# A change to a kernel

A Trainium2 kernel in raw Bass. Each change is traced through the code before it is run; then its result is given, and at the end why.

## The inputs

The reference program's inputs, by name, type and shape:

~~~text
x: float32 [2, 1024, 256]
cond_2048: float32 [2, 512]
cond_1024: float32 [2, 256]
mask_BxS_ik0: int32 [2, 1024]
mask_BxS_ff1: float32 [2, 1024]
L0_cond_ln_g: float32 [256]
L0_cond_ln_b: float32 [256]
L0_cond_ada_w: float32 [768, 512]
L0_cond_ada_b: float32 [768]
L0_cond_in_proj_w: float32 [1024, 256]
L0_cond_conv_w: float32 [512, 4]
L0_cond_conv_b: float32 [512]
L0_cond_x_proj_w: float32 [96, 512]
L0_cond_dt_proj_w: float32 [512, 64]
L0_cond_dt_proj_b: float32 [512]
L0_cond_A_log: float32 [512, 16]
L0_cond_D_param: float32 [512]
L0_cond_out_proj_w: float32 [256, 512]
L1_cond_norm1_g: float32 [256]
L1_cond_norm1_b: float32 [256]
L1_cond_norm2_g: float32 [256]
L1_cond_norm2_b: float32 [256]
L1_cond_Wx: float32 [512, 256]
L1_cond_bx: float32 [512]
L1_cond_Wz: float32 [512, 256]
L1_cond_bz: float32 [512]
L1_cond_Wf: float32 [256, 512]
L1_cond_bf: float32 [256]
L1_cond_Wada: float32 [768, 512]
L1_cond_bada: float32 [768]
L1_cond_Wc1: float32 [512, 512]
L1_cond_bc1: float32 [512]
L1_cond_Wc2: float32 [512, 512]
L1_cond_bc2: float32 [512]
L1_cond_Wdbc1: float32 [96, 512]
L1_cond_Wdt1: float32 [512, 64]
L1_cond_bdt1: float32 [512]
L1_cond_Alog1: float32 [512, 16]
L1_cond_Dp1: float32 [512]
L1_cond_Wdbc2: float32 [96, 512]
L1_cond_Wdt2: float32 [512, 64]
L1_cond_bdt2: float32 [512]
L1_cond_Alog2: float32 [512, 16]
L1_cond_Dp2: float32 [512]
L2_cond_norm_scale: float32 [256]
L2_cond_norm_bias: float32 [256]
L2_cond_Wq: float32 [256, 256]
L2_cond_bq: float32 [256]
L2_cond_Wk: float32 [256, 256]
L2_cond_bk: float32 [256]
L2_cond_Wv: float32 [256, 256]
L2_cond_bv: float32 [256]
L2_cond_film_emb_W: float32 [512, 512]
L2_cond_film_emb_b: float32 [512]
L2_cond_film_norm_scale: float32 [256]
L2_cond_film_norm_bias: float32 [256]
L2_cond_film_out_W: float32 [256, 256]
L2_cond_film_out_b: float32 [256]
L3_cond_norm_w: float32 [256]
L3_cond_norm_b: float32 [256]
L3_cond_q_w: float32 [256, 256]
L3_cond_q_b: float32 [256]
L3_cond_k_w: float32 [256, 256]
L3_cond_k_b: float32 [256]
L3_cond_v_w: float32 [256, 256]
L3_cond_v_b: float32 [256]
L3_cond_emb_w: float32 [512, 512]
L3_cond_emb_b: float32 [512]
L3_cond_sb_norm_w: float32 [256]
L3_cond_sb_norm_b: float32 [256]
L3_cond_out_w: float32 [256, 256]
L3_cond_out_b: float32 [256]
~~~

## The kernel

This version passes the check below. Parts that the changes do not touch are left out, as marked.

~~~python
import concourse.bass as bass
import concourse.mybir as mybir
from concourse.alu_op_type import AluOpType as ALU
from contextlib import ExitStack
F32 = mybir.dt.float32
BF16 = mybir.dt.bfloat16
I32 = mybir.dt.int32
ACT = mybir.ActivationFunctionType
AX = mybir.AxisListType
P = 128
BATCH = 2
SEQ = 1024
D = 256
DI = 512
NS = 16
RANK = 64
# ... lines 17 to 22 left out
TT = SEQ // P
TC = 512
CHUNKS = SEQ // TC
XP = RANK + 2 * NS
PAIRS = KE // 2
# ... lines 28 to 40 left out
W0_IN, W0_XP, W0_OUT, NW0 = 0, KD * 2 * DI, KD * 2 * DI + KE * XP, KD * 2 * DI + KE * XP + KE * D
# ... lines 42 to 44 left out
W1_F = W1_XP + 2 * KE * XP
# ... lines 46 to 49 left out
K_EXP = K_MAX + 3
MASKED = -1000000.0
QH = 4
QUADS = HEADS // QH
# ... lines 54 to 60 left out
for _b in range(BATCH):
    STAGES += [("0xT", _b, 4), ("0in", _b, 16), ("0xp", _b, 2), ("0dt", _b, 8)]
# ... lines 63 to 67 left out
for _b in range(BATCH):
    STAGES += [("1x", _b, 8), ("1c", _b, 16)]
    for _d in range(2):
        STAGES += [(f"1xp{_d}", _b, 2), (f"1dt{_d}", _b, 8)]
# ... lines 72 to 84 left out
FIRST = {}
_n = 0
for _name, _b, _count in STAGES:
    FIRST[_name, _b] = _n
    _n += _count
def build(nc, x, cond_t, cols_in, rows_in, ada_w, ada_b, w0, w1, wdt, w23, mask2_row, mask2_col, mask3_row, mask3_col,
          out):
    ctx = ExitStack()
    with ctx:
        def sb(name, shape, dt=F32):
            return ctx.enter_context(nc.sbuf_tensor(name, shape, dt))
        def sem(name):
            return ctx.enter_context(nc.semaphore(name))
        xt = sb("xt", [P, BATCH * TT, D])
        xn_next = sb("xn_next", [P, TT, D])
        slots = sb("slots", [P, 5, KE * SEQ])
        wl1 = sb("wl1", [P, max(NW1, 4 * TT * D)])
        wdts = sb("wdts", [RANK, 3, DI])
# ... lines 103 to 106 left out
        hbuf = sb("hbuf", [P, 2, KE, TC])
        cbuf = sb("cbuf", [P, 2, TC])
        hlast = sb("hlast", [P, KE, NS])
        bcs = sb("bcs", [3 * 2 * NS, SEQ], BF16)
        ident = sb("ident", [P, P])
        pick = sb("pick", [3 * 2 * NS, 2 * NS], BF16)
        heads = sb("heads", [P, P])
        diag_d = sb("diag_d", [P, 3, KE, P])
        stats = sb("stats", [P, TT, 6])
        mv = sb("mv", [P, TT, 2])
        std = sb("std", [P, TT])
        rstd = sb("rstd", [P, TT])
        gain = sb("gain", [P, D])
        shift = sb("shift", [P, D])
        sct = sb("sct", [P, KE, BATCH])
        eps = sb("eps", [P, 1])
        warm = sb("warm", [P, 64])
        keep2 = sb("keep2", [P, BATCH * TT])
        m2c = sb("m2c", [P, BATCH * TT], I32)
        m3c = sb("m3c", [P, BATCH * TT])
# ... lines 127 to 132 stand in the diff
        scr_max = nc.dram_tensor("scr_max", [JOBS, 3, UNITS, P], BF16)
        A, B, C, E, F = range(5)
        def chan(s):
            return slots[:, s, :].rearrange("p (e t) -> p e t", e=KE)
        def tok(s, half):
            return slots[:, s, half * TT * D:(half + 1) * TT * D].rearrange("p (i d) -> p i d", i=TT)
        def wide(s, half):
            return slots[:, s, half * KD * SEQ:(half + 1) * KD * SEQ].rearrange("p (k t) -> p k t", k=KD)
        def per_token(v):
            return v.rearrange("p (i o) -> p i o", o=1).to_broadcast([P, TT, D])
        def per_column(v):
            return v.rearrange("p (o d) -> p o d", o=1).to_broadcast([P, TT, D])
        w0s = slots[:, F, :]
        adaw = [slots[:, A, 0:KE * ADA[0]].rearrange("p (k n) -> p k n", k=KE),
                wl1[:, 0:KE * NREST].rearrange("p (k n) -> p k n", k=KE)]
        hflat = hbuf[:, :, :, :].rearrange("p a e t -> p (a e t)")
        adas = [hflat[0:BATCH, 0:ADA[0]], wl23[0:BATCH, 0, 0:NREST]]
        adab = [slots[0:BATCH, E, 0:ADA[0]], wl23[0:BATCH, 1, 0:NREST]]
        x1 = wl23[:, 0, :].rearrange("p (i d) -> p i d", i=TT)
# ... lines 152 to 157 stand in the diff
        SCANS = [("0", 0, 0, C, False), ("0", 1, 0, C, False)]
        for b in range(BATCH):
            SCANS += [("1", b, 1, C, False), ("1", b, 2, F, True)]
        ld_x, ld_ada = ([sem(f"{n}{i}") for i in range(2)] for n in ("ld_x", "ld_ada"))
        ld_small, ld_masks, ld_w0, ld_w1, ld_w23 = (sem(n) for n in ("ld_small", "ld_masks", "ld_w0", "ld_w1", "ld_w23"))
        x1_normalized, x1_conditioned, xn_normalized = sem("x1_normalized"), sem("x1_conditioned"), sem("xn_normalized")
        ld_rows, ld_adarows = sem("ld_rows"), sem("ld_adarows")
        made, consts_ready = sem("made"), sem("consts_ready")
        prod, evac = sem("prod"), sem("evac")
        dve_step, act_step, pool_step = sem("dve_step"), sem("act_step"), sem("pool_step")
        sct_ready, ada_ready, ada_stored = sem("sct_ready"), sem("ada_ready"), sem("ada_stored")
        cols_ready = sem("cols_ready")
        a_ready = sem("a_ready")
        var_ready, std_ready, xn_ready = sem("var_ready"), sem("std_ready"), sem("xn_ready")
        conv_ready, u_ready = sem("conv_ready"), sem("u_ready")
# ... lines 173 to 179 stand in the diff
        y_out = sem("y_out")
        both_added, gated, x_updated = sem("both_added"), sem("gated"), sem("x_updated")
        rows_used = sem("rows_used")
        stored = sem("stored")
        ld_mask2, q_shifted, q_exp, qn_ready = sem("ld_mask2"), sem("q_shifted"), sem("q_exp"), sem("qn_ready")
        v_ready, k_masked, k_exp, kn_ready = sem("v_ready"), sem("k_masked"), sem("k_exp"), sem("kn_ready")
        outer_ready, h_conditioned, h_ready = sem("outer_ready"), sem("h_conditioned"), sem("h_ready")
        ld_mask3, mask_split, mask_stored = sem("ld_mask3"), sem("mask_split"), sem("mask_stored")
        qk_split, parts_stored, ones_set = sem("qk_split"), sem("parts_stored"), sem("ones_set")
        ld_stack = [sem(f"ld_stack{n}") for n in range(QUADS)]
        ld_max = [sem(f"ld_max{n}") for n in range(QUADS)]
        scored, maxed = sem("scored"), sem("maxed")
        max_found, max_turned, max_read = sem("max_found"), sem("max_turned"), sem("max_read")
        max_split, max_stored = sem("max_split"), sem("max_stored")
        v3_ready, quads_clear, v_quad_ready = sem("v3_ready"), sem("quads_clear"), sem("v_quad_ready")
        shifted, exped, weighed_v = sem("shifted"), sem("exped"), sem("weighed_v")
        o_out, o_turned, inverted, normalized = sem("o_out"), sem("o_turned"), sem("inverted"), sem("normalized")
        class Layer2:
            def __init__(self, areas, scalars, head_scalars):
                as_tok = lambda a: a.rearrange("p (i d) -> p i d", i=TT)
# ... lines 200 to 205 left out
                self.never = areas[5][:, KD * P:KD * P + SEQ]
# ... lines 207 to 238 left out
        def sync_layer2(sp):
            for b in range(BATCH):
                sp.dma_start(L2[b].mask, mask2_row[b:b + 1, :].to_broadcast([P, SEQ])).then_inc(ld_mask2, 16)
        def sync_mask3(sp):
            for b in range(BATCH):
                if b:
                    sp.wait_ge(mask_split, b)
                sp.dma_start(bc_raw, mask3_row[b:b + 1, :].to_broadcast([XP - RANK, SEQ])).then_inc(ld_mask3, 16)
                sp.wait_ge(mask_split, b + 1)
                for n in range(3):
                    sp.dma_start(scr_mask[b, n:n + 1, :], bcs[2 * NS * n:2 * NS * n + 1, :]).then_inc(mask_stored, 16)
                sp.wait_ge(mask_stored, 48 * (b + 1))
        def sync_layer3(sp):
# ... lines 252 to 258 left out
            def load_stack(job):
# ... lines 260 to 263 left out
                        sp.dma_start(stacks[quad][r * HD:(r + 1) * HD, side], src).then_inc(ld_stack[quad], 16)
                mask_src = scr_mask[b].rearrange("r (o t) -> r o t", o=1).to_broadcast([3, QH, SEQ])
                sp.dma_start(stacks[quad][K_MAX - 3:K_MAX, 1], mask_src).then_inc(ld_stack[quad], 16)
            def load_max(job):
                sp.wait_ge(max_split, job + 1)
                for n in range(3):
                    sp.dma_start(scr_max[job, n], max_parts[n]).then_inc(max_stored, 16)
                sp.wait_ge(max_stored, 48 * (job + 1))
                quad = job % QUADS
                sp.dma_start(stacks[quad][K_MAX:K_EXP, 0], scr_max[job].rearrange("r (h i) n -> r h (i n)", i=TT)).then_inc(ld_max[quad], 16)
            store_parts(0)
            sp.wait_ge(ones_set, 1)
            for job in range(QUADS - 1):
                load_stack(job)
            store_parts(1)
            sp.wait_ge(ones_set, 2)
            load_stack(QUADS - 1)
            load_max(0)
            for job in range(JOBS):
                if job + 1 < JOBS:
                    load_max(job + 1)
# ... lines 285 to 294 stand in the diff
                    else:
                        pool.wait_ge(scanned, cc * NS * KE + n * KE + 2 * p + 2)
                    h = hbuf[:, k, 2 * p:2 * p + 2, :]
                    pool.tensor_tensor(h, h, cbuf[:, k:k + 1, :].to_broadcast([P, 2, TC]), ALU.mult).then_inc(weighed, 1)
            with pool.Fori(0, NS // 2) as i:
                for k in range(2):
                    state(i * 2 + k, k)
        def pool_norms(pool, b):
            pool.wait_ge(x1_normalized, b + 1)
            pool.tensor_tensor(x1, x1, per_column(gain[:, :]), ALU.mult).then_inc(pool_step, 1)
            pool.wait_ge(pool_step, 2 * b + 1)
            pool.tensor_tensor(x1, x1, per_column(shift[:, :]), ALU.add).then_inc(x1_conditioned, 1)
            pool.wait_ge(xn_normalized, b + 1)
            pool.tensor_tensor(xn_next[:, :, :], xn_next[:, :, :], per_column(rows[:, R_G2:R_G2 + D]), ALU.mult).then_inc(pool_step, 1)
            pool.wait_ge(pool_step, 2 * b + 2)
            pool.tensor_tensor(xn_next[:, :, :], xn_next[:, :, :], per_column(rows[:, R_B2:R_B2 + D]), ALU.add).then_inc(xn_ready, 1)
        def pool_attention(pool):
            pool.wait_ge(x_updated, 3 * BATCH)
            pool.memset(slots[96:K_EXP, A:E, :], TWO_ONES).then_inc(ones_set, 1)
            pool.wait_ge(ones_set, 1)
# ... lines 315 to 333 left out
        def tensor_attention(pe, bank, to_wide, project, to_tokens):
            w2, w3 = (wl23[:, n, :].rearrange("p (w k m) -> p w k m", w=4, k=KD) for n in range(2))
            for b in range(BATCH):
                if b:
                    pe.wait_ge(xn_ready, 2 * BATCH + b + 1)
                    to_wide(FIRST["2xT", b], L2[b].xn)
                    pe.wait_ge(evac, FIRST["2xT", b] + 4)
# ... lines 341 to 343 left out
            for b in range(BATCH):
                pe.wait_ge(kn_ready, b + 1)
                g = FIRST["2k", b]
                for pair in range(TT // 2):
                    ps = bank(g)
                    for q in range(2):
                        t0 = (pair * 2 + q) * P
                        for k in range(KD):
                            last = pe.transpose(ps[:, q * D + k * P:q * D + (k + 1) * P], L2[b].kT[:, k, t0:t0 + P], ident[:, :])
                    last.then_inc(prod, 1)
                    g += 1
            for b in range(BATCH):
                pe.wait_ge(evac, FIRST["2k", b] + 4)
                pe.wait_ge(v_ready, b + 1)
                ps = bank(FIRST["2m", b])
                for k in range(KD):
                    for i in range(TT):
                        last = pe.matmul(ps[:, k * P:(k + 1) * P], L2[b].v[:, i, k * P:(k + 1) * P],
                                         L2[b].k[:, i, k * P:(k + 1) * P], start=i == 0, stop=i == TT - 1)
                last.then_inc(prod, 1)
# ... lines 364 to 366 left out
            for b in range(BATCH):
                pe.wait_ge(evac, FIRST["2qT", b] + 4)
                pe.wait_ge(outer_ready, b + 1)
                g = FIRST["2y", b]
                for pair in range(TT // 2):
                    ps = bank(g)
                    for q in range(2):
                        t0 = (pair * 2 + q) * P
                        for k in range(KD):
                            last = pe.matmul(ps[:, q * D + k * P:q * D + (k + 1) * P], L2[b].qT[:, k, t0:t0 + P],
                                             L2[b].outer[:, k, :], start=True, stop=True)
                    last.then_inc(prod, 1)
# ... lines 379 to 382 left out
            for b in range(BATCH):
                pe.wait_ge(xn_ready, 3 * BATCH + b + 1)
                to_wide(FIRST["3xT", b], x3[b])
                pe.wait_ge(evac, FIRST["3qT", b])
# ... lines 387 to 389 left out
            pe.wait_ge(evac, FIRST["3hT", 0])
            def max_tile(job, i, n, banks):
                st, h, half = stacks[job % QUADS], n // 2, n % 2
                lhs = st[0:K_MAX, 0, h, bass.ds(i * P, P)] if not isinstance(i, int) else st[0:K_MAX, 0, h, i * P:(i + 1) * P]
                pe.wait_ge(maxed, i * (2 * QH) + (job * 2 * UNITS + n + 5 - banks))
                pe.matmul(psum[:, 8 - banks + n % banks, :], lhs, st[0:K_MAX, 1, h, half * 512:half * 512 + 512],
# ... lines 396 to 400 left out
            def turn_max(job):
                pe.wait_ge(max_found, job + 1)
                pe.transpose(psum[0:UNITS, 6, 0:P], row_max, ident[:, :]).then_inc(max_turned, 1)
            def scores(job, i, h):
                st = stacks[job % QUADS]
                lhs = st[0:K_EXP, 1, h, bass.ds(i * P, P)] if not isinstance(i, int) else st[0:K_EXP, 1, h, i * P:(i + 1) * P]
                pe.wait_ge(exped, i * QH + (job * UNITS + h + 1))
                for half in range(2):
                    last = pe.matmul(psum[:, 2 + h % 2 * 2 + half, :], lhs, st[0:K_EXP, 0, h, half * 512:half * 512 + 512],
                                     start=True, stop=True)
                last.then_inc(shifted, 1)
# ... lines 412 to 415 left out
            def weigh(job, i, h, half):
                if half == 0:
# ... lines 418 to 421 left out
                ins = pe.matmul(psum[h * 32:h * 32 + 32, half, :], v_quad[job % 2][:, i, h, :],
                                probs[:, h, half * 512:half * 512 + 512], start=i == 0, stop=i == TT - 1)
                if half:
# ... lines 425 to 435 left out
            for job in range(JOBS):
# ... lines 437 to 468 left out
                for i in range(TT):
                    last = pe.transpose(psum[:, i // 4, i % 4 * P:(i % 4 + 1) * P], oT[:, i * P:(i + 1) * P], ident[:, :])
                last.then_inc(o_turned, 1)
            pe.wait_ge(normalized, JOBS + 1)
            film_products(pe, "3", 1, y3, h3T, w3[:, 3], to_wide, to_tokens)
        def film_products(pe, layer, n, h, hT, w, to_wide, to_tokens):
            for b in range(BATCH):
                pe.wait_ge(h_ready, n * BATCH + b + 1)
                to_wide(FIRST[layer + "hT", b], h[b])
                pe.wait_ge(evac, FIRST[layer + "hT", b] + 4)
                to_tokens(FIRST[layer + "out", b], hT[b], w, KD)
        def scalar_attention(act, move, wide_out, tokens_out, project_out, deviation, load_table):
# ... lines 481 to 498 left out
            for b in range(BATCH):
                g = FIRST["2m", b]
                move(g, L2[b].outer, psum[:, g % 8, 0:KD * P].rearrange("p (k e) -> p k e", k=KD))
# ... lines 502 to 507 left out
            def split_out(g, dst, hi, bias):
                hi = part(hi, "p (k t) -> p k t", k=KD)
                for mt in range(KD):
                    for half in range(2):
                        at = half * 512
                        act.wait_ge(prod, g + 1)
                        act.activation(hi[:, mt, at:at + 512], psum[:, g % 8, :], ACT.Identity, bias=cols[:, bias + mt:bias + mt + 1])
                        move(g, dst[:, mt, at:at + 512], bias=cols[:, bias + mt:bias + mt + 1])
# ... lines 516 to 529 left out
            for job in range(JOBS):
                with act.Fori(0, TT) as i:
                    for h in range(QH):
                        act.wait_ge(shifted, i * QH + (job * UNITS + h + 1))
                        act.wait_ge(weighed_v, i * QH + (job * UNITS + h + 1))
                        act.activation(probs[:, h, :], psum[:, 2 + h % 2 * 2:4 + h % 2 * 2, :].rearrange("p a t -> p (a t)"),
# ... lines 536 to 547 left out
        def vector_attention(dve, link, normalize, condition, affine, shift_queries):
            def film(layer, n, h, o):
# ... lines 550 to 553 left out
                for b in range(BATCH):
                    dve.wait_ge(evac, FIRST[layer + "out", b] + 4)
# ... lines 556 to 570 left out
            for b in range(BATCH):
# ... lines 572 to 574 left out
                dve.wait_ge(evac, FIRST["2v", b] + 4)
                link(dve.tensor_tensor(m.v, m.v, per_column(rows[:, R_BV:R_BV + D]), ALU.add))
                dve.tensor_tensor(m.v, m.v, per_token(keep2[:, b * TT:(b + 1) * TT]), ALU.mult).then_inc(v_ready, 1)
                dve.wait_ge(evac, FIRST["2kT", b] + 4)
                link(dve.tensor_tensor(m.kT, m.kT, m.never.rearrange("p (o t) -> p o t", o=1).to_broadcast([P, KD, SEQ]), ALU.add))
# ... lines 580 to 591 left out
            for b in range(BATCH):
                dve.wait_ge(evac, FIRST["2m", b] + 1)
                dve.tensor_tensor(L2[b].outer, L2[b].outer, heads[:, :].rearrange("p (o e) -> p o e", o=1).to_broadcast([P, KD, P]),
                                  ALU.mult).then_inc(outer_ready, 1)
            dve.wait_ge(evac, FIRST["2y", BATCH - 1] + 4)
# ... lines 597 to 606 left out
            for b in range(BATCH):
                for side, (src, parts) in enumerate(((q3T[b], q_parts), (k3T, k_parts))):
                    dve.wait_ge(evac, FIRST[("3qT", "3kT")[side], b] + 4)
# ... lines 610 to 616 left out
                token_mask = m3c[:, b * TT:(b + 1) * TT].rearrange("p (i o) -> p i o", o=1).to_broadcast([P, TT, D])
                link(dve.tensor_tensor(v3[b], v3[b], per_column(rows[:, R_BV:R_BV + D]), ALU.add))
                dve.tensor_tensor(v3[b], v3[b], token_mask, ALU.mult).then_inc(v3_ready, 1)
            def max_tiles(job, start, stop, banks):
                with dve.Fori(start, stop) as i:
                    for h in range(QH):
                        for half in range(2):
                            dve.wait_ge(scored, i * (2 * QH) + (job * 2 * UNITS + 2 * h + half + 1))
                            dve.tensor_reduce(half_max[:, half, bass.ds(i + h * TT, 1)], psum[:, 8 - banks + (2 * h + half) % banks, :],
# ... lines 626 to 631 left out
            def split_max(job):
                dve.wait_ge(max_turned, job + 1)
                ins = dve.tensor_scalar(neg_max, psum[0:UNITS, 6, 0:P], -1.0, None, ALU.mult)
# ... lines 635 to 646 left out
            for job in range(JOBS):
# ... lines 648 to 655 left out
                dve.tensor_copy(oT, psum[:, 0:2, :].rearrange("p a t -> p (a t)")).then_inc(o_out, 1)
                dve.wait_ge(o_turned, job + 1)
                sums = psum[:, 0:2, :].rearrange("p a (i h c) -> p (a i) h c", h=QH, c=32)
# ... lines 659 to 661 left out
                dve.tensor_tensor(dst, sums[:, :, :, 0:HD], inv3.rearrange("p i (h o) -> p i h o", o=1)
                                  .to_broadcast([P, TT, QH, HD]), ALU.mult).then_inc(normalized, 1)
# ... lines 664 to 667 left out
        def over_head(v):
            return v.rearrange("p (n o) -> p n o", o=1).to_broadcast([P, TT * HEADS, HD])
        block = ctx.enter_context(nc.Block())
        @block.sync
        def _(sp):
# ... lines 673 to 676 left out
            def load_conditioning(n):
                sp.dma_start(adab[n], ada_b[:, parts[n]].to_broadcast([BATCH, parts[n].stop - parts[n].start])).then_inc(ld_ada[n], 16)
# ... lines 679 to 683 left out
            sp.dma_start(cols[:, :], cols_in).then_inc(ld_small, 16)
            load_conditioning(0)
            load_x(0)
            sp.dma_start(rows[:, :], rows_in[0:1, :].to_broadcast([P, NROWS])).then_inc(ld_rows, 16)
            sp.dma_start(w0s[:, 0:NW0], w0).then_inc(ld_w0, 16)
            sp.dma_start(wdts[:, :, :], wdt).then_inc(ld_w0, 16)
            store_conditioning(0)
            sp.wait_ge(ada_stored, 16)
            def load_rows(layer):
                sp.dma_start(rows[:, :], rows_in[layer - 1:layer, :].to_broadcast([P, NROWS])).then_inc(ld_rows, 16)
            def load_conditioning_rows(layer, dst):
                for b in range(BATCH):
                    src = scr_ada[b:b + 1, ADA0[layer]:ADA0[layer] + ADA[layer]]
                    sp.dma_start(dst[:, b, 0:ADA[layer]], src.to_broadcast([P, ADA[layer]])).then_inc(ld_adarows, 16)
            load_conditioning_rows(0, ada)
            load_x(1)
            load_conditioning(1)
            sp.dma_start(m2c[:, :], mask2_col).then_inc(ld_masks, 16)
            sp.dma_start(m3c[:, :], mask3_col).then_inc(ld_masks, 16)
            store_conditioning(1)
# ... lines 704 to 714 stand in the diff
            sp.dma_start(wl23[:, 1, :], w23[:, 1, :]).then_inc(ld_w23, 16)
            sp.wait_ge(rows_used, 3)
            load_rows(3)
            load_conditioning_rows(3, ada)
            sync_layer3(sp)
            for b in range(BATCH):
                sp.wait_ge(x_updated, (len(ADA) - 1) * BATCH + b + 1)
                sp.dma_start(out[b].rearrange("(i p) d -> p i d", p=P), xt[:, b * TT:(b + 1) * TT, :]).then_inc(stored, 16)
            sp.wait_ge(stored, 16 * BATCH)
        @block.gpsimd
        def _(pool):
            pool.memset(ident[:, :], 0.0).then_inc(made, 1)
            pool.memset(pick[:, :], 0.0).then_inc(made, 1)
            pool.memset(heads[:, :], 1.0).then_inc(made, 1)
            pool.wait_ge(made, 3)
            pool.affine_select(out=ident[:, :], in_=ident[:, :], compare_op=ALU.not_equal, fill=1.0, base=0,
                               pattern=[[-1, P]], channel_multiplier=1).then_inc(made, 1)
            for part in range(3):
                pool.affine_select(out=pick[:, :], in_=pick[:, :], compare_op=ALU.not_equal, fill=1.0,
                                   base=-2 * NS * part, pattern=[[-1, 2 * NS]], channel_multiplier=1).then_inc(made, 1)
# ... lines 735 to 743 left out
            for s in range(len(SCANS)):
                if s in (1, 2):
                    pool_norms(pool, s - 1)
                _, _, _, slot, _ = SCANS[s]
# ... lines 748 to 750 left out
                for c in range(CHUNKS):
# ... lines 752 to 754 left out
        def _(pe):
            def bank(g):
                if g >= 8:
                    pe.wait_ge(evac, g - 7)
                return psum[:, g % 8, :]
            def to_wide(g, src):
                for k in range(KD):
                    for half in range(2):
                        ps = bank(g)
                        for q in range(4):
                            last = pe.transpose(ps[:, q * P:(q + 1) * P], src[:, half * 4 + q, k * P:(k + 1) * P], ident[:, :])
                        last.then_inc(prod, 1)
                        g += 1
            def project(g, w, src, m_tiles, k_tiles, m=P):
                for mt in range(m_tiles):
                    for half in range(2):
                        ps = bank(g)
                        for k in range(k_tiles):
                            last = pe.matmul(ps[0:m, :], w[:, k, mt * m:(mt + 1) * m], src[:, k, half * 512:half * 512 + 512],
                                             start=k == 0, stop=k == k_tiles - 1)
                        last.then_inc(prod, 1)
                        g += 1
            def to_tokens(g, src, w, k_tiles):
                for pair in range(TT // 2):
                    ps = bank(g)
                    for q in range(2):
                        t0 = (pair * 2 + q) * P
                        for k in range(k_tiles):
                            last = pe.matmul(ps[:, q * D:(q + 1) * D], src[:, k, t0:t0 + P], w[:, k, :],
                                             start=k == 0, stop=k == k_tiles - 1)
                    last.then_inc(prod, 1)
                    g += 1
            def conditioning(n):
                pe.wait_ge(ld_ada[n], 32)
                for g, (at, size) in enumerate(ADA_PIECES[n]):
                    ps = bank(FIRST["ada", n] + g)
                    for k in range(KE):
                        a0 = at - ADA0[n]
                        last = pe.matmul(ps[0:BATCH, 0:size], sct[:, k, :], adaw[n][:, k, a0:a0 + size], start=k == 0, stop=k == KE - 1)
                    last.then_inc(prod, 1)
# ... lines 795 to 798 left out
            pe.wait_ge(ld_w0, 32)
            w_in = w0s[:, W0_IN:W0_XP].rearrange("p (k m) -> p k m", k=KD)
            w_xp = w0s[:, W0_XP:W0_OUT].rearrange("p (k m) -> p k m", k=KE)
            w_out = w0s[:, W0_OUT:NW0].rearrange("p (k m) -> p k m", k=KE)
            def scan_inputs(s, b, xp, dt, wt, low, beside=None):
                pe.wait_ge(evac, FIRST[xp, b] + 2)
                g = FIRST[dt, b]
                for mt in range(KE):
                    for half in range(2):
                        pe.matmul(bank(g), wt[:, mt * P:(mt + 1) * P], low[:, half * 512:half * 512 + 512],
                                  start=True, stop=True).then_inc(prod, 1)
                        g += 1
                if beside:
                    g = beside()
                pe.wait_ge(evac, g)
                pe.wait_ge(bc_ready, s + 1)
                for c in range(CHUNKS):
                    chunk(s, c)
                pe.wait_ge(y_out, (s + 1) * CHUNKS * KE)
            def chunk(s, c):
# ... lines 819 to 836 stand in the diff
                            pe.wait_ge(weighed, cc * NS * PAIRS + n * PAIRS + e // 2 + 1)
# ... lines 838 to 844 stand in the diff
                        pe.wait_ge(y_out, (cc - 1) * KE + e + 1)
# ... lines 846 to 861 stand in the diff
            wc1 = wl1[:, W1_C:W1_XP].rearrange("p (d k m) -> p d k m", d=2, k=KE)
            wxp1 = wl1[:, W1_XP:W1_F].rearrange("p (d k m) -> p d k m", d=2, k=KE)
            wf1 = wl1[:, W1_F:NW1].rearrange("p (k m) -> p k m", k=KE)
            w2 = wl23[:, 0, :].rearrange("p (w k m) -> p w k m", w=4, k=KD)
            def layer1_head(b):
                pe.wait_ge(xn_ready, BATCH + b + 1)
                to_wide(FIRST["1xT", b], xn_next)
                pe.wait_ge(ld_w1, 16)
                pe.wait_ge(evac, FIRST["1z", b])
                project(FIRST["1z", b], wz1, wide(E, 1), KE, KD)
            def layer2_head():
                pe.wait_ge(xn_ready, 2 * BATCH + 1)
                to_wide(FIRST["2xT", 0], xn_next)
                pe.wait_ge(ld_w23, 16)
                pe.wait_ge(evac, FIRST["2q", 0])
                to_tokens(FIRST["2q", 0], L2[0].xT, w2[:, 0], KD)
            pe.wait_ge(a_ready, 1)
            for b in range(BATCH):
                pe.wait_ge(xn_ready, b + 1)
                to_wide(FIRST["0xT", b], xn_next if b else tok(E, 0))
                pe.wait_ge(evac, FIRST["0in", b])
                project(FIRST["0in", b], w_in, wide(E, 1), 2 * KE, KD)
                pe.wait_ge(u_ready, (b + 1) * KE)
                project(FIRST["0xp", b], w_xp, chan(C), 1, KE, XP)
                scan_inputs(b, b, "0xp", "0dt", wdts[:, 0, :], dt_low, None if b else lambda: conditioning(1))
# ... lines 887 to 890 left out
            for b in range(BATCH):
                project(FIRST["1x", b], wx1, wide(E, 1), KE, KD)
                pe.wait_ge(evac, FIRST["1z", b] + 8)
                for d in range(2):
                    project(FIRST["1c", b] + 8 * d, wc1[:, d], chan(A), KE, KE)
                pe.wait_ge(evac, FIRST["1xp0", b])
                project(FIRST["1xp0", b], wxp1[:, 0], chan(C), 1, KE, XP)
                def backward_projection():
                    project(FIRST["1xp1", b], wxp1[:, 1], chan(F), 1, KE, XP)
                    return FIRST["1xp1", b] + 2
                scan_inputs(2 + 2 * b, b, "1xp0", "1dt0", wdts[:, 1, :], dt_low, backward_projection)
                scan_inputs(3 + 2 * b, b, "1xp1", "1dt1", wdts[:, 2, :], xp_late[0:RANK, :])
# ... lines 903 to 910 left out
        def _(act):
# ... lines 912 to 916 left out
            def move(g, dst, src=None, func=ACT.Identity, **kw):
                act.wait_ge(prod, g + 1)
                ps = psum[:, g % 8, :] if src is None else src
                act.activation(dst, ps, func, **kw).then_inc(evac, 1)
            def wide_out(g, dst):
                for k in range(KD):
                    for half in range(2):
                        move(g, dst[:, k, half * 512:half * 512 + 512])
                        g += 1
            def tokens_out(g, dst):
                for pair in range(TT // 2):
                    move(g, dst[:, pair * 2:pair * 2 + 2, :], psum[:, g % 8, :].rearrange("p (q d) -> p q d", q=2))
                    g += 1
            def project_out(g, dst, m_tiles, func=ACT.Identity, bias=None):
                for mt in range(m_tiles):
                    for half in range(2):
                        kw = {} if bias is None else {"bias": cols[:, bias + mt:bias + mt + 1]}
                        move(g, dst[:, mt, half * 512:half * 512 + 512], func=func, **kw)
# ... lines 935 to 945 left out
            def projection_out(g, dst):
                for half in range(2):
                    move(g + half, dst[:, half * 512:half * 512 + 512], psum[0:XP, (g + half) % 8, :])
            def scan_inputs(s, b, xp, dt, c_dtb):
                if s == 4:
                    act.wait_ge(mask_split, BATCH)
                if xp != "1xp1":
                    projection_out(FIRST[xp, b], xp_out)
# ... lines 954 to 959 left out
                        e = step - 1
                        act.wait_ge(abs_ready, s * KE + e + 1)
                        act.activation(tmp[:, e, :], tmp[:, e, :], ACT.Exp).then_inc(exp_ready, 1)
                for e in range(KE):
                    act.wait_ge(exp_ready, s * KE + e + 1)
                    act.activation(tmp[:, e, :], tmp[:, e, :], ACT.Ln, bias=1.0).then_inc(log_ready, 1)
                load_table(ACT.Exp)
                if s == 0:
                    act.wait_ge(ld_ada[1], 32)
                    conditioning_out(1)
                if xp == "1xp0":
                    projection_out(FIRST["1xp1", b], xp_late)
                act.wait_ge(dt_ready, (s + 1) * KE)
                for c in range(CHUNKS):
                    chunk(s, c)
            def chunk(s, c):
                _, b, which, slot, backward = SCANS[s]
                cc = s * CHUNKS + c
                at = (CHUNKS - 1 - c if backward else c) * TC
                end = 0 if backward else TC - 1
# ... lines 980 to 991 stand in the diff
                            act.wait_ge(scanned, u - 1)
                        a = cols[:, bass.ds(n + (c_a + e * NS), 1)] if not isinstance(n, int) else \
                            cols[:, c_a + e * NS + n:c_a + e * NS + n + 1]
                        if c < CHUNKS - 1 and e == 1 and not (first and k == 0):
                            save(n + (-1), 1 - k, 1)
                        if c < CHUNKS - 1 and e == 3:
                            save(n, k, 0)
                        act.activation(psum[:, 6 + e % 2, :], dt[:, e, at:at + TC], ACT.Exp, scale=a).then_inc(decay, 1)
                def save(n, k, pair):
                    col = hlast[:, 2 * pair:2 * pair + 2, n:n + 1] if isinstance(n, int) else \
                        hlast[:, 2 * pair:2 * pair + 2, bass.ds(n, 1)]
                    act.activation(col, hbuf[:, k, 2 * pair:2 * pair + 2, end:end + 1], ACT.Identity).then_inc(saved, 1)
                def sums_out(c):
                    cc = s * CHUNKS + c
                    at = (CHUNKS - 1 - c if backward else c) * TC
                    act.wait_ge(summed, (cc + 1) * NS * KE)
                    for e in range(KE):
                        act.activation(chan(slot)[:, e, at:at + TC], psum[:, e, :], ACT.Identity).then_inc(y_out, 1)
                state(0, 0, True)
                if c:
# ... lines 1012 to 1016 left out
                if c < CHUNKS - 1:
                    act.wait_ge(scanned, (cc + 1) * NS * KE)
# ... lines 1019 to 1021 left out
            def conditioning_out(n):
                for g, (at, size) in enumerate(ADA_PIECES[n], FIRST["ada", n]):
                    move(g, adas[n][:, at - ADA0[n]:at - ADA0[n] + size], psum[0:BATCH, g % 8, 0:size])
# ... lines 1025 to 1034 left out
            for b in range(BATCH):
# ... lines 1036 to 1046 left out
                scan_inputs(b, b, "0xp", "0dt", C_DTB)
# ... lines 1048 to 1050 left out
            for b in range(BATCH):
# ... lines 1052 to 1057 left out
                for d in range(2):
                    scan_inputs(2 + 2 * b + d, b, f"1xp{d}", f"1dt{d}", C_BDT + d * KE)
# ... lines 1060 to 1067 left out
        def _(dve):
# ... lines 1069 to 1074 left out
            def normalize(src, dst, signal=None):
                norms[0] += 1
                for i in range(TT):
                    last = dve.bn_stats(stats[:, i, :], src[:, i, :])
                link(last)
                for i in range(TT):
                    last = dve.bn_aggr(mv[:, i, :], stats[:, i, :])
                last.then_inc(var_ready, 1)
                dve.wait_ge(std_ready, norms[0])
                link(dve.reciprocal(rstd[:, :], std[:, :]))
                for i in range(TT):
                    last = dve.tensor_scalar(dst[:, i, :], src[:, i, :], mv[:, i, 0:1], rstd[:, i:i + 1], ALU.subtract, ALU.mult)
                if signal is None:
                    link(last)
                else:
                    last.then_inc(signal, 1)
# ... lines 1091 to 1099 left out
            def split_rows(raw):
# ... lines 1101 to 1103 left out
                dve.tensor_copy(bcs[0:2 * NS, :], bc_hi)
                dve.tensor_copy(bcs[2 * NS:4 * NS, :], bc_mid)
                return dve.tensor_tensor(bcs[4 * NS:6 * NS, :], bc_rest, bc_mid, ALU.subtract)
            def affine(t, at):
                link(dve.tensor_tensor(t, t, per_column(rows[:, at:at + D]), ALU.mult))
                return dve.tensor_tensor(t, t, per_column(rows[:, at + D:at + 2 * D]), ALU.add)
            def shift_queries(b):
                m = L2[b]
                dve.wait_ge(evac, FIRST["2q", b] + 4)
                link(dve.tensor_tensor(m.q, m.q, per_column(rows[:, R_BQ:R_BQ + D]), ALU.add))
                link(dve.tensor_reduce(m.head_max, by_head(m.q), AX.X, ALU.max))
                dve.tensor_tensor(by_head(m.q), by_head(m.q), over_head(m.head_max), ALU.subtract).then_inc(q_shifted, 1)
            def split_mask(b):
                dve.wait_ge(ld_mask3, 16 * (b + 1))
                if b:
                    dve.wait_ge(mask_stored, 48 * b)
                link(dve.tensor_scalar(bc_raw, bc_raw, 1.0, -MASKED, ALU.subtract, ALU.mult))
                split_rows(bc_raw).then_inc(mask_split, 1)
            def scan_inputs(s, b, xp, dt, slot):
                dve.wait_ge(evac, FIRST[xp, b] + 2)
# ... lines 1124 to 1129 stand in the diff
                    dve.scalar_tensor_tensor(tmp[:, e, :], v[:, e, :], -1.0, v[:, e, :], ALU.mult, ALU.min).then_inc(abs_ready, 1)
                for e in range(KE):
                    dve.wait_ge(log_ready, s * KE + e + 1)
                    dve.scalar_tensor_tensor(v[:, e, :], v[:, e, :], 0.0, tmp[:, e, :], ALU.max, ALU.add).then_inc(dt_ready, 1)
                for e in range(KE // 2):
                    dve.wait_ge(dt_ready, s * KE + e + 1)
                    dve.tensor_tensor(tmp[:, e, :], v[:, e, :], src[:, e, :], ALU.mult).then_inc(w_ready, 1)
                if s == 0:
                    conditioning_bias(1)
                dve.wait_ge(w_ready, (s + 1) * (KE // 2))
                for c in range(CHUNKS):
                    chunk(s, c)
            def chunk(s, c):
                backward = SCANS[s][4]
                cc = s * CHUNKS + c
                at = (CHUNKS - 1 - c if backward else c) * TC
                w = chan(E)
                way = slice(None, None, -1) if backward else slice(None)
                def load(n, k, p, c=c):
                    cc = s * CHUNKS + c
                    at = (CHUNKS - 1 - c if backward else c) * TC
                    if c == 0 and isinstance(n, int) and n == 0 and p == 1:
                        dve.wait_ge(w_late, (s + 1) * (KE // 2))
                    dve.wait_ge(bcast, n + (cc * NS + 1))
# ... lines 1154 to 1160 stand in the diff
                    for e in (2 * p, 2 * p + 1):
                        dve.wait_ge(decay, n * KE + (cc * NS * KE + e + 1))
                        h = hbuf[:, k, e, way]
                        if c == 0:
                            start = 0.0
                        else:
                            start = hlast[:, e, n:n + 1] if isinstance(n, int) else hlast[:, e, bass.ds(n, 1)]
                        dve.tensor_tensor_scan(h, psum[:, 6 + e % 2, way], h, start, ALU.mult, ALU.add).then_inc(scanned, 1)
                def state(n, k):
                    load(n, k, 1)
                    scan(n, k, 0)
                    load(n + 1, 1 - k, 0)
                    scan(n, k, 1)
                if c == 0:
                    load(0, 0, 0)
                else:
                    dve.wait_ge(saved, (s * (CHUNKS - 1) + c) * NS * PAIRS)
                for k in range(2):
                    state(k, k)
                with dve.Fori(1, NS // 2 - 1) as i:
# ... lines 1181 to 1185 left out
                if c < CHUNKS - 1:
# ... lines 1187 to 1189 left out
            for at, n in ((C_A, KE * NS), (C_A1, 2 * KE * NS)):
                dve.tensor_scalar(cols[:, at:at + n], cols[:, at:at + n], -1.0, None, ALU.mult)
            dve.wait_ge(consts_ready, 1)
            for which in range(3):
                for e in range(KE):
                    col = (C_D if which == 0 else C_D1 + (which - 1) * KE) + e
                    last = dve.tensor_scalar(diag_d[:, which, e, :], ident[:, :], cols[:, col:col + 1], None, ALU.mult)
            last.then_inc(a_ready, 1)
            def conditioning_bias(n):
                dve.wait_ge(evac, FIRST["ada", n] + len(ADA_PIECES[n]))
# ... lines 1200 to 1216 left out
            def layer1_second_norm(b):
                dve.wait_ge(x1_conditioned, b + 1)
                dve.wait_ge(evac, (FIRST["1xT", b - 1] if b else FIRST["0xT", BATCH - 1]) + 4)
# ... lines 1220 to 1228 left out
            for b in range(BATCH):
# ... lines 1230 to 1233 left out
                for e in range(KE):
                    dve.wait_ge(evac, FIRST["0in", b] + 2 * e + 2)
                    for tap in range(CONV):
                        wcol = cols[:, C_CONVW + e * CONV + CONV - 1 - tap:C_CONVW + e * CONV + CONV - tap]
                        if tap == 0:
                            last = dve.tensor_scalar(u[:, e, :], xi[:, e, :], wcol, None, ALU.mult)
                        else:
                            last = dve.scalar_tensor_tensor(u[:, e, tap:SEQ], xi[:, e, 0:SEQ - tap], wcol, u[:, e, tap:SEQ],
                                                            ALU.mult, ALU.add)
                        if tap < CONV - 1:
                            link(last)
                    last.then_inc(conv_ready, 1)
                if b == BATCH - 1:
                    layer1_second_norm(0)
                scan_inputs(b, b, "0xp", "0dt", C)
                for e in range(KE):
                    dve.wait_ge(y_out, ((b + 1) * CHUNKS - 1) * KE + e + 1)
                    dve.tensor_tensor(chan(C)[:, e, :], chan(C)[:, e, :], chan(B)[:, e, :], ALU.mult).then_inc(gated, 1)
                dve.wait_ge(evac, FIRST["0out", b] + 4)
# ... lines 1253 to 1258 left out
            for b in range(BATCH):
# ... lines 1260 to 1267 left out
                else:
                    dve.wait_ge(evac, FIRST["1xT", b] + 4)
# ... lines 1270 to 1275 left out
                for d in range(2):
                    scan_inputs(2 + 2 * b + d, b, f"1xp{d}", f"1dt{d}", (C, F)[d])
                for step in range(KE + 1):
                    if step < KE:
                        dve.wait_ge(y_out, ((4 + 2 * b) * CHUNKS - 1) * KE + step + 1)
# ... lines 1281 to 1287 left out
                dve.wait_ge(evac, FIRST["1out", b] + 4)
# ... lines 1289 to 1293 left out
def pack(inputs):
# ... lines 1295 to 1310 left out
    def put(at, v):
        v = chans(v)
        cols[:, at:at + v.shape[1]] = v
# ... lines 1314 to 1341 left out
def kernel(**inputs):
# ... lines 1343 to 1348 left out
    for name, value in pack(inputs).items():
        value = np.ascontiguousarray(value)
        arrays["in_" + name] = value
        args.append(nc.dram_tensor("in_" + name, value.shape, mb.dt.from_np(value.dtype), kind="ExternalInput").ap())
    args.append(nc.dram_tensor("out_0", (BATCH, SEQ, D), mb.dt.float32, kind="ExternalOutput").ap())
# ... lines 1354 to 1356 left out
~~~

## The check

Each version is built for the chip and then run in the instruction-level simulator with its race detector on. The run must end, and the outputs must be finite and agree with the reference within bounds. A version can fail by a data race, a semaphore race, a deadlock, NaN or inf, wrong values, a read of memory that it has not written, or a refusal by the build. The simulator fills memory that was never written with NaN and refuses most reads of bytes that still belong to an earlier tile.

## Change 1, to the kernel above

~~~diff
--- before.py
+++ after.py
@@ -127,6 +127,7 @@
         small = sb("small", [P, 6 * KD])
         head_scale = sb("head_scale", [P, 32])
         psum = ctx.enter_context(nc.psum_tensor("psum", [P, 8, 512], F32))
+        scr_c = nc.dram_tensor("scr_c", [6, NS, SEQ], F32)
         scr_ada = nc.dram_tensor("scr_ada", [BATCH, NADA], F32)
         scr_qk = nc.dram_tensor("scr_qk", [BATCH, 2, 3, D, SEQ], BF16)
         scr_mask = nc.dram_tensor("scr_mask", [BATCH, 3, SEQ], BF16)
@@ -152,6 +153,7 @@
         ada1 = wl23[:, 1, 0:BATCH * ADA[1]].rearrange("p (b n) -> p b n", b=BATCH)
         xp_out = hflat[0:XP, 0:SEQ]
         xp_late = ada[:, :, :].rearrange("p b n -> p (b n)")[0:XP, 0:SEQ]
+        c_early, c_late = xp_out[RANK + NS:XP, :], xp_late[RANK + NS:XP, :]
         dt_low, bc_raw, bc_rest = xp_out[0:RANK, :], xp_out[RANK:XP, :], hflat[RANK:XP, SEQ:2 * SEQ]
         bc_hi = hflat[RANK:XP, 2 * SEQ:2 * SEQ + SEQ // 2].bitcast(BF16)
         bc_mid = hflat[RANK:XP, 2 * SEQ + SEQ // 2:3 * SEQ].bitcast(BF16)
@@ -173,7 +175,7 @@
         bc_ready = sem("bc_ready")
         abs_ready, exp_ready, log_ready, dt_ready, w_ready, w_late = (sem(n) for n in (
             "abs_ready", "exp_ready", "log_ready", "dt_ready", "w_ready", "w_late"))
-        bcast, c_out = sem("bcast"), sem("c_out")
+        bcast, c_stored, ld_c = sem("bcast"), sem("c_stored"), [sem(f"ld_c{k}") for k in range(2)]
         dbu, decay = sem("dbu"), sem("decay")
         scanned, weighed, summed = sem("scanned"), sem("weighed"), sem("summed")
         saved = sem("saved")
@@ -285,10 +287,21 @@
                 if job + QUADS < JOBS:
                     sp.wait_ge(shifted, (job + 1) * UNITS)
                     load_stack(job + QUADS)
+        def stream_c(sp, s, xp, b, rows_from):
+            sp.wait_ge(evac, FIRST[xp, b] + 2)
+            sp.dma_start(scr_c[s], rows_from).then_inc(c_stored, 16)
+            sp.wait_ge(c_stored, 16 * (s + 1))
+            for c in range(CHUNKS):
+                at = (CHUNKS - 1 - c if SCANS[s][4] else c) * TC
+                for n in range(NS):
+                    m = (s * CHUNKS + c) * NS + n
+                    if m >= 2:
+                        sp.wait_ge(weighed, (m - 1) * PAIRS)
+                    sp.dma_start(cbuf[:, n % 2, :], scr_c[s, n:n + 1, at:at + TC].to_broadcast([P, TC])).then_inc(ld_c[n % 2], 16)
         def pool_chunk(pool, s, c):
             cc = s * CHUNKS + c
             def state(n, k):
-                pool.wait_ge(c_out, cc * NS + n + 1)
+                pool.wait_ge(ld_c[k], 8 * n + (8 * (cc * NS - k) + 16))
                 for p in range(PAIRS):
                     if c < CHUNKS - 1:
                         pool.wait_ge(saved, s * (CHUNKS - 1) * NS * PAIRS + n * PAIRS + p + 1)
@@ -704,11 +717,17 @@
             sp.dma_start(wl1[:, 0:NW1], w1).then_inc(ld_w1, 16)
             sp.wait_ge(ada_stored, 32)
             load_conditioning_rows(1, ada1)
+            stream_c(sp, 0, "0xp", 0, c_early)
+            stream_c(sp, 1, "0xp", 1, c_early)
+            stream_c(sp, 2, "1xp0", 0, c_early)
+            stream_c(sp, 3, "1xp1", 0, c_late)
             sp.wait_ge(rows_used, 1)
             load_rows(2)
             sp.dma_start(wl23[:, 0, :], w23[:, 0, :]).then_inc(ld_w23, 16)
             sp.wait_ge(x_updated, BATCH + 1)
             sync_mask3(sp)
+            stream_c(sp, 4, "1xp0", 1, c_early)
+            stream_c(sp, 5, "1xp1", 1, c_late)
             sp.wait_ge(rows_used, 2)
             load_conditioning_rows(2, ada)
             sync_layer2(sp)
@@ -819,18 +838,14 @@
                 _, b, which, slot, backward = SCANS[s]
                 cc = s * CHUNKS + c
                 at = (CHUNKS - 1 - c if backward else c) * TC
-                def spread(n, c=c):
+                def spread(n, k, c=c):
                     cc = s * CHUNKS + c
                     at = (CHUNKS - 1 - c if backward else c) * TC
-                    if cc or not isinstance(n, int) or n:
-                        pe.wait_ge(dbu, n * PAIRS + cc * NS * PAIRS)
-                        pe.wait_ge(c_out, cc * NS + n)
-                    for half in range(2):
-                        row = pick[:, half * NS + n:half * NS + n + 1] if isinstance(n, int) else \
-                            pick[:, bass.ds(n + half * NS, 1)]
-                        last = pe.matmul(psum[:, 4 + half, :], row.to_broadcast([96, P]), bcs[:, at:at + TC],
-                                         start=True, stop=True)
-                    last.then_inc(bcast, 1)
+                    if cc or not isinstance(n, int) or n >= 2:
+                        pe.wait_ge(dbu, n * PAIRS + (cc * NS - 1) * PAIRS)
+                    row = pick[:, n:n + 1] if isinstance(n, int) else pick[:, bass.ds(n, 1)]
+                    pe.matmul(psum[:, 4 + k, :], row.to_broadcast([96, P]), bcs[:, at:at + TC],
+                              start=True, stop=True).then_inc(bcast, 1)
                 def add_state(n, k, pair, final=False):
                     for e in (2 * pair, 2 * pair + 1):
                         if e % 2 == 0:
@@ -838,7 +853,7 @@
                         pe.matmul(psum[:, e, :], ident[:, :], hbuf[:, k, e, :], start=False, stop=final,
                                   skip_group_check=True).then_inc(summed, 1)
                 if c == 0:
-                    spread(0)
+                    spread(0, 0)
                 src = chan(slot)
                 for e in range(KE):
                     if c:
@@ -846,16 +861,16 @@
                     pe.matmul(psum[:, e, :], diag_d[:, which, e, :], src[:, e, at:at + TC], start=True, stop=False,
                               skip_group_check=True)
                 if c == 0:
-                    spread(1)
+                    spread(1, 1)
                 with pe.Fori(0, NS // 2 - 1) as i:
                     for k in range(2):
                         add_state(i * 2 + k, k, 0)
-                        spread(i * 2 + (k + 2))
+                        spread(i * 2 + (k + 2), k)
                         add_state(i * 2 + k, k, 1)
                 for k in range(2):
                     add_state(NS - 2 + k, k, 0, k == 1)
                     if c < CHUNKS - 1:
-                        spread(k, c + 1)
+                        spread(k, k, c + 1)
                     add_state(NS - 2 + k, k, 1, k == 1)
             wx1 = wl1[:, W1_X:W1_Z].rearrange("p (k m) -> p k m", k=KD)
             wz1 = wl1[:, W1_Z:W1_C].rearrange("p (k m) -> p k m", k=KD)
@@ -980,12 +995,6 @@
                 dt = chan(A)
                 c_a = C_A if which == 0 else C_A1 + (which - 1) * KE * NS
                 def state(n, k, first):
-                    act.wait_ge(bcast, cc * NS + n + 1)
-                    if not first:
-                        act.wait_ge(weighed, cc * NS * PAIRS + (n - 1) * PAIRS)
-                    elif cc:
-                        act.wait_ge(weighed, (cc - 1) * NS * PAIRS + (NS - 1 + k) * PAIRS)
-                    act.activation(cbuf[:, k, :], psum[:, 5, :], ACT.Identity).then_inc(c_out, 1)
                     for e in range(KE):
                         u = cc * NS * KE + n * KE + e
                         if not (isinstance(u, int) and u < 2):
@@ -1124,6 +1133,7 @@
                 if s:
                     dve.wait_ge(summed, s * CHUNKS * NS * KE)
                 split_rows(xp_late[RANK:XP, :] if xp == "1xp1" else bc_raw).then_inc(bc_ready, 1)
+                dve.wait_ge(c_stored, 16 * (s + 1))
                 v, tmp, src = chan(A), chan(E), chan(slot)
                 for e in range(KE):
                     dve.wait_ge(evac, FIRST[dt, b] + 2 * e + 2)
@@ -1154,7 +1164,7 @@
                     if cc or not isinstance(n, int) or n >= 2:
                         dve.wait_ge(summed, n * KE + ((cc * NS - 2) * KE + 2 * p + 2))
                     dve.tensor_tensor(hbuf[:, k, 2 * p:2 * p + 2, :], w[:, 2 * p:2 * p + 2, at:at + TC],
-                                      psum[:, 4, :].rearrange("p (o t) -> p o t", o=1).to_broadcast([P, 2, TC]),
+                                      psum[:, 4 + k, :].rearrange("p (o t) -> p o t", o=1).to_broadcast([P, 2, TC]),
                                       ALU.mult).then_inc(dbu, 1)
                 def scan(n, k, p):
                     dve.wait_ge(dbu, n * PAIRS + (cc * NS * PAIRS + p + 1))
~~~

### Trace

1. Hunks in order.
   - New DRAM tensor `scr_c` [6, 16, 1024] F32.
   - Views `c_early` and `c_late`: partitions 80 to 95 of `xp_out` (in `hbuf`) and of `xp_late` (in `ada`).
   - Semaphore `c_out` goes; `c_stored` and `ld_c[0..1]` come.
   - New `stream_c` on the sync queue. The pool's `state` waits on `ld_c[k]`.
   - Six `stream_c` calls are placed in the sync program: four after `load_conditioning_rows(1, ada1)`, two after `sync_mask3`.
   - `spread` makes one matmul into bank 4 + k, with a new `dbu` wait. Its callers pass k.
   - ScalarE's `state` loses its `bcast` and `weighed` waits and the copy of bank 5 to `cbuf`.
   - VectorE's `scan_inputs` gains `dve.wait_ge(c_stored, 16 * (s + 1))`.
   - VectorE's `load` reads bank 4 + k.

2. Operands. `scr_c[s]` is [16, 1024], and `c_early` is rows 80 to 95 by 1024, so the shapes agree. The load of `scr_c[s, n:n+1, at:at + TC]` is [1, 512], broadcast to [128, 512], which is the shape of `cbuf[:, n % 2, :]`. The Trainium skill's DMA page permits a repeated source. Both transfers are SBUF to DRAM or the reverse, and PSUM is not touched. No SBUF is added.

3. Does `ld_c` count correctly? State m = cc * 16 + n of parity k is DMA number (m - k)/2 + 1 on its semaphore, so it needs 8(m - k) + 16.
   - cc = 0, n = 0, k = 0 gives 16. n = 1, k = 1 gives 8 - 8 + 16 = 16. n = 2 gives 32.
   - cc = 1, n = 0 gives 128 + 16 = 144, the ninth DMA.
   - The last, cc = 11, n = 15, k = 1, gives 120 + 8 * 175 + 16 = 1536 = 96 * 16.
   
   The printed formula `8 * n + (8 * (cc * NS - k) + 16)` gives these values. Refill m waits for `weighed` >= 2(m - 1), so state m - 2 has been multiplied. Two DMAs on one `ld_c` are therefore never in flight together. This closes.

4. Does `spread` overwrite bank 4 + k while VectorE still reads it? For global state m the wait is `dbu` >= 2(m - 1), which covers both pairs of state m - 2, the earlier user of that bank.
   - n = 2 at cc = 0 waits for 2. n = 9 waits for 16. n = 0 at cc = 1 waits for 30.
   - VectorE issues `dbu` as state n pair 0, pair 1, then n + 1 pair 0, so the count identifies the state.
   - `bcast` rises once per state, as `load` expects (n + cc * 16 + 1).
   
   PE can write bank 5 while VectorE reads bank 4, and the Trainium skill's PSUM page lets different banks run together.

5. What did ScalarE lose with its `bcast` wait? Its first decays go to banks 6 and 7. Before the chunks it has passed the `prod` waits of the dt projections and of `conditioning_out(1)` or `projection_out(FIRST["1xp1", b], xp_late)`, so PE's earlier writes are done. Later decays wait `scanned, u - 1`. The save at e = 1 waits for `scanned` of the whole previous state, and the one at e = 3 for e = 0 and 1. No gap opens here.

6. Can VectorE overwrite `c_early` before it is stored? `hbuf` is first rewritten by `load`, after the new `c_stored` wait, so that is covered. The visible `split_rows` lines write `bcs`; lines 1101 to 1103 are left out.

7. The sync queue issues in order and blocks at its waits, and the new VectorE wait needs progress on that queue. What must sync pass before `stream_c(sp, 0, ...)`? The printed order is `store_conditioning(1)`, `sp.dma_start(wl1[:, 0:NW1], w1)`, `sp.wait_ge(ada_stored, 32)`, `load_conditioning_rows(1, ada1)`, then `stream_c(sp, 0, "0xp", 0, c_early)`. The first increment of `c_stored` thus lies behind `ada_stored` >= 32. `ada_stored` reaches 16 from `store_conditioning(0)`, which is waited for at once by `sp.wait_ge(ada_stored, 16)`. The other 16 come from `store_conditioning(1)`.

8. Who makes the data of `store_conditioning(1)`? It is `adas[1]`, in `wl23`.
   - PE computes it in `conditioning(1)`, called as `beside` of scan 0.
   - ScalarE moves it out in its `scan_inputs` under `if s == 0: act.wait_ge(ld_ada[1], 32); conditioning_out(1)`. That stands after the loop `act.wait_ge(exp_ready, s * KE + e + 1)` with its Ln, and the Exp before it waits on `abs_ready, s * KE + e + 1`.
   - VectorE adds the bias in `conditioning_bias(1)`, under `if s == 0` in its own `scan_inputs`, after the `dt_ready` and `w_ready` work.
   
   The body of `store_conditioning` (lines 679 to 683) is left out. A store of conditioning that the passing kernel consumes correctly must follow these producers.

9. Where does VectorE stand? In scan 0 it waits for `evac` of "0xp", runs `split_rows(...).then_inc(bc_ready, 1)`, then meets `dve.wait_ge(c_stored, 16)`. The loop that raises `abs_ready` comes only afterwards. With `c_stored` = 0:
   - VectorE stops with `abs_ready` = 0.
   - ScalarE evacuates the dt projections, then stops at `act.wait_ge(abs_ready, 1)`, so it never reaches `conditioning_out(1)`.
   - `conditioning_bias(1)` is never issued, since it follows the blocked wait in VectorE's own stream.
   - Sync never stores conditioning part 1; `ada_stored` stays at 16 and the wait for 32 holds.
   - `stream_c` for s = 0 is never reached, so `c_stored` stays 0.

10. Can anything else break the ring? `c_stored` is raised only in `stream_c`, and all its calls are on sync after the wait for 32. Nothing before scan 0 calls `conditioning_out(1)` or `conditioning_bias(1)` in the printed lines; batch 0's scan is the only one with s == 0. In the old code VectorE had no wait on sync between `split_rows` and the bias, so the ring did not exist.

11. The later placements matter less. Scans 4 and 5 follow `sync_mask3`, and ScalarE waits `mask_split, BATCH` at s == 4, so `bc_raw` is free by then.

12. Forecast: the counts of `ld_c`, `dbu` and `bcast` agree, and no race shows in the new buffers. The ring VectorE (`c_stored` 16), ScalarE (`abs_ready`), sync (conditioning part 1, `ada_stored` 32) holds in the first scan on every schedule, before any state is computed. The run should stop there without ending. The one unseen piece is the wait inside `store_conditioning`, and the data flow requires it.

Verdict before the run: it deadlocks (chance of passing: 4 in 100).

### Result

The version deadlocked.

~~~text
DeadlockException: Deadlock detected!
simulate(): machine quiescent with 19 timeline(s) still parked — deadlock:
  core 0 I-1405: parked on SemWait { wait: SyncWait { sync_type: semaphore, id: 117, ant_name: Some("evac"), wait_mode: sem_ge_imm, wait_value: Some(36), wait_reg: None }, receive_overhead_ns: 12 }
  core 0 I-6363: parked on SemWait { wait: SyncWait { sync_type: semaphore, id: 132, ant_name: Some("abs_ready"), wait_mode: sem_ge_imm, wait_value: Some(1), wait_reg: None }, receive_overhead_ns: 8 }
  core 0 I-711: parked on SemWait { wait: SyncWait { sync_type: semaphore, id: 135, ant_name: Some("dt_ready"), wait_mode: sem_ge_imm, wait_value: Some(3), wait_reg: None }, receive_overhead_ns: 35 }
[cut]
~~~

## Trying a fix

Step 9 found this fault: I-6363, parked on `abs_ready` 1, is ScalarE; `dt_ready` 3 lies further down the same chain. The `evac` 36 wait's owner is not printed and the message is cut. The added `c_stored` wait must follow `conditioning_bias(1)` and precede `load`.

~~~diff
--- before.py
+++ after.py
@@ -1134,5 +1134,4 @@
                     dve.wait_ge(summed, s * CHUNKS * NS * KE)
                 split_rows(xp_late[RANK:XP, :] if xp == "1xp1" else bc_raw).then_inc(bc_ready, 1)
-                dve.wait_ge(c_stored, 16 * (s + 1))
                 v, tmp, src = chan(A), chan(E), chan(slot)
                 for e in range(KE):
@@ -1147,4 +1146,5 @@
                 if s == 0:
                     conditioning_bias(1)
+                dve.wait_ge(c_stored, 16 * (s + 1))
                 dve.wait_ge(w_ready, (s + 1) * (KE // 2))
                 for c in range(CHUNKS):
~~~

Conditioning part 1 no longer needs `c_stored`, so `ada_stored` can reach 32 and `stream_c` can start. The moved wait still precedes every `load` into `hbuf`, and the printed work it now follows writes only `chan(A)`, `chan(E)` and, in `conditioning_bias(1)`, `adas[1]`. The remaining risks are a left-out line that writes `c_early`, a left-out wait between the later scans that needs the sync queue, and a race that the stop in scan 0 hid. The counts of `ld_c`, `dbu` and `bcast` agree, so a pass is more likely. Chance of passing: 77 in 100.

The patched version passed the check.

The pass confirms that moving the wait opens the ring and that no second fault was hidden from the checker; the patched version was not run on a chip. The patch cures the fault, adds no order, and gives up nothing of the change. From scan 1 on, the store of `c_early` or `c_late` may now overlap the softplus loops; in scan 0 it still comes after them, because it follows the wait for `ada_stored` 32. Issuing the first store to `scr_c` ahead of `store_conditioning(1)` would likely open the ring too; that was not run.

## Why change 1 failed

The rule, read from the code, is that an engine's stream stops at an unmet wait, so a wait must not stand before work that its own producer needs. Before the change VectorE had no wait on the sync queue between `split_rows` and `conditioning_bias(1)`. A chip would be harmed too: the Trainium skill's page on hangs names unsatisfiable semaphore waits as a cause (not run).

The trace in hindsight. The forecast was right. Step 9 decided it, joining the wait in VectorE's stream to steps 7 and 8. Recounted, the `ld_c` targets 144 and 1536, the `dbu` waits 2, 16 and 30, and the first `c_stored` target of 16 agree with the code. Two statements are loose, and neither bears on the ring. Step 6 says that `hbuf` is first rewritten by `load`, but `bc_hi`, `bc_mid` and `bc_rest` are also views of `hbuf`, in other columns than `c_early`, and `split_rows` likely works in them before the wait. Step 9 has ScalarE evacuate the dt projections before it stops; the printed `e = step - 1` suggests that the evacuations are interleaved with the Exp, so that it likely stops with some of them still to do. Step 8 rested on the left-out body of `store_conditioning`, inferred from data flow; the deadlock and the patched version, which moves only that one wait, support the inference. Step 6 left lines in `split_rows` unseen, and step 10 spoke of the printed lines only. The pass also settles, for the checker, the counts and the bank reuse in steps 3 to 5.

To carry over. When a new wait is added to an engine's stream, follow the stream that raises its semaphore back through its earlier waits, and check that none needs, directly or through other engines, work which the waiting engine issues after the new wait.
